# A change to a kernel

A Trainium2 kernel in raw Bass. Each change is traced through the code before it is run; then its result is given, and at the end why.

## The inputs

From the reference program:

~~~python
kernel_name = 'mk_gnn_resnorm_d4_gnn_r8_05caa0'
~~~

The reference program's inputs, by name, type and shape:

~~~text
x: float32 [6250, 96]
src: int32 [200000]
dst: int32 [200000]
edge_attr_96: float32 [200000, 96]
L0_gnn_W: float32 [96, 96]
L0_gnn_att_src: float32 [4, 24]
L0_gnn_att_dst: float32 [4, 24]
L0_gnn_bias: float32 [96]
L0_gnn_gamma: float32 [96]
L0_gnn_beta: float32 [96]
L1_gnn_weight: float32 [96, 96]
L1_gnn_bias: float32 [96]
L2_gnn_Wq: float32 [96, 96]
L2_gnn_bq: float32 [96]
L2_gnn_Wk: float32 [96, 96]
L2_gnn_bk: float32 [96]
L2_gnn_We: float32 [96, 96]
L2_gnn_be: float32 [96]
L2_gnn_Wv: float32 [96, 96]
L2_gnn_bv: float32 [96]
L3_gnn_W1: float32 [96, 96]
L3_gnn_b1: float32 [96]
L3_gnn_W2: float32 [96, 96]
L3_gnn_b2: float32 [96]
~~~

## The kernel

This version passes the check below. Parts that the changes do not touch are left out, as marked.

~~~python
from contextlib import ExitStack
import concourse.bass as bass
from concourse import mybir
P = 128
NODES = 6250
EDGES = 200000
D = 96
NB = -(-NODES // P)
TAIL = NODES - (NB - 1) * P
GROUP = 4
GROUPS = 4
BODY = GROUP * GROUPS
EDGE_TILES = -(-EDGES // P)
STEPS = -(-(EDGE_TILES + NB - 1) // BODY) * BODY
ITERS = STEPS // BODY
TILES = STEPS
REACHED = STEPS - NB + 1
NSC = -(-STEPS // P)
PITCH = 104
H0, C0 = 4, 24
H2, C2 = 8, 12
PARTS0 = 3 * 2 * H0
T0 = D + H0
NO_NODE = 60000
PB = 7
PROJ_ITERS = NB // PB
TILE_ROWS = TILES // 16
E0, E1 = 1, GROUP - 1
BIG = 1000.0
F32 = mybir.dt.float32
BF16 = mybir.dt.bfloat16
I32 = mybir.dt.int32
ALU = mybir.AluOpType
ACT = mybir.ActivationFunctionType
AX = mybir.AxisListType.X
RMAX = bass.bass_isa.ReduceOp.max
VECTORS = ["L0_gnn_att_src", "L0_gnn_att_dst", "L0_gnn_bias", "L0_gnn_gamma", "L0_gnn_beta",
           "L3_gnn_b1", "L3_gnn_b2"]
HALVES = ((0, NB // 2 + 1), (NB // 2 + 1, NB))
assert TILES % 16 == 0 and PROJ_ITERS * PB == NB and TILES * P >= EDGES
def gnn_stack(nc, ins, out):
    with ExitStack() as ctx:
        def sb(name, shape, dt=F32):
            return ctx.enter_context(nc.sbuf_tensor(name, shape, dt))
        def sem(name):
            return ctx.enter_context(nc.semaphore(name))
        def sems(name, n):
            return [sem(f"{name}{i}") for i in range(n)]
        table = [nc.dram_tensor(f"table{i}", [NB * P, w], F32).ap() for i, w in enumerate([T0, D, 2 * D, D, D])]
        eproj = nc.dram_tensor("eproj", [TILES * P, D], F32).ap()
        row_dram = nc.dram_tensor("row_dram", [2, NSC * P], I32).ap()
        xres = sb("xres", [P, NB, D])
# ... lines 53 to 56 left out
        tab = sb("tab", [P, NB * 2 * D])
        tmp = sb("tmp", [P, NB, D])
        accv = acc[:, :].rearrange("p (w c) -> p w c", w=NB)
        tab96 = tab[:, 0:NB * D].rearrange("p (w c) -> p w c", w=NB)
# ... lines 61 to 63 left out
        heads = sb("heads", [P, 2, NB * H2])
        mean, var, std, rstd = (node[:, i, :] for i in range(4))
        in_deg, out_deg, ci, cj, dinv, lone, dtmp = (node[:, i, :] for i in range(4, 11))
        gmax = sb("gmax", [P, 2, H0])
        WORDS = 3
# ... lines 69 to 87 left out
        vrow = {n: vecs[:, i, :] for i, n in enumerate(VECTORS)}
        cols = sb("cols", [P, GROUPS, GROUP, WORDS], I32)
        dcol, locol, hicol = (cols[:, :, :, :].bitcast(BF16)[:, :, :, c] for c in (2, 3, 4))
        gath = sb("gath", [P, BODY, 2 * D])
# ... lines 92 to 99 left out
        def behind(n):
            at[0] += n
            return tab[:, at[0] - n:at[0]]
# ... lines 103 to 110 left out
        ps = ctx.enter_context(nc.psum_tensor("ps", [P, 8, 512], F32))
# ... lines 112 to 120 left out
        s_ready = sem("s_ready")
        s_table = sem("s_table")
# ... lines 123 to 135 left out
        logits = sems("logits", GROUPS)
# ... lines 137 to 145 left out
        eout_ready = sems("eout_ready", GROUPS)
        estored = sems("estored", GROUPS)
        add_link = sems("add_link", BODY)
        link = [sems(f"link{q}_", 4) for q in range(GROUPS)]
        pool_step = sem("pool_step")
        proj_staged = sem("proj_staged")
        proj_turned = sems("proj_turned", 2)
        proj_sb = sems("proj_sb", 2)
        proj_done = sems("proj_done", PB)
        proj_out = sems("proj_out", PB)
        def bc(ap, n):
            return ap.unsqueeze(len(ap.shape)).broadcast_to(list(ap.shape) + [n])
        def mid(ap, n):
            return ap.unsqueeze(1).broadcast_to([ap.shape[0], n] + list(ap.shape[1:]))
        step_col = dtmp[:, 0:NSC]
# ... lines 161 to 178 left out
        def load_blocks(engine, s):
            return nc.values_load_multi_w_load_instructions(
                wrow[0:1, bass.ds(s, GROUP)], engines=[engine], min_val=0, max_val=(NB - 1) * PITCH,
                skip_runtime_bounds_check_because="the setup writes at most (NB - 1) * PITCH")[1]
        block = ctx.enter_context(nc.Block())
        @block.sync
        def _(sp):
            sp.dma_start(tmp[0:TILE_ROWS, 0:16 * P // D + 1, :].rearrange("p a b -> p (a b)")[:, 0:16 * P].bitcast(I32),
                         ins["dst"].rearrange("(p t) -> p t", p=TILE_ROWS)).then_inc(s_load_dst, 16)
            xv = ins["x"][0:(NB - 1) * P, :].rearrange("(w p) c -> p w c", p=P)
            sp.wait_ge(s_const, 1)
            sp.dma_start(xres[:, 0:NB - 1, :], xv).then_inc(s_load, 16)
            sp.dma_start(xres[0:TAIL, NB - 1, :], ins["x"][(NB - 1) * P:, :]).then_inc(s_load, 16)
            for t, n in ((w0, "L0_gnn_W"), (w1, "L1_gnn_weight"), (w3a, "L3_gnn_W1"), (w3b, "L3_gnn_W2"), (we, "L2_gnn_We")):
                sp.dma_start(t[0:D, 0:D], ins[n]).then_inc(s_load, 16)
# ... lines 194 to 198 left out
            for n in VECTORS:
                v = ins[n]
                v = v.rearrange("h c -> (h c)") if len(v.shape) == 2 else v
                sp.dma_start(vrow[n], v.partition_broadcast(P)).then_inc(s_load, 16)
            sp.wait_ge(s_eidx, 1)
            for i in range(2):
# ... lines 205 to 208 left out
                sp.dma_start(r[:, 0:STEPS], row_dram[i:i + 1, 0:STEPS]).then_inc(s_wrap, 16)
                sp.dma_start(r[:, STEPS:], row_dram[i:i + 1, 0:BODY]).then_inc(s_wrap, 16)
            def store_table(i, view):
                sp.wait_ge(s_ready, READY[f"table{i}"])
                sp.dma_start(table[i].rearrange("(w p) c -> p w c", p=P), view).then_inc(s_table, 16)
            attr = ins["edge_attr_96"].rearrange("(t p) c -> p t c", p=P)
            proj = eproj.rearrange("(t p) c -> p t c", p=P)
            def load_attributes(q, first, n):
                sp.dma_start(eattr[:, q * GROUP:q * GROUP + n, :], attr[:, bass.ds(first, n), :]).then_inc(ein[q], 16)
            def store_projected(q, i, first, n):
                sp.wait_ge(eout_ready[q], i)
                sp.dma_start(proj[:, bass.ds(first, n), :], eout[:, q, 0:n, :]).then_inc(estored[q], 16)
            for q in range(GROUPS):
                sp.sem_inc(estored[q], 16)
# ... lines 223 to 232 left out
                sp.wait_ge(eturned[q], ITERS)
                load_attributes(q, base + q * E1, E1)
                store_projected(q, ITERS, base - (GROUPS - q) * E0, E0)
            store_table(1, tab96)
            with sp.Fori(1, ITERS, 1) as k:
                i = sp.snap(k + ITERS)
                for q in range(GROUPS):
# ... lines 240 to 248 left out
            def load_projected(s, q):
                at = nc.values_load_multi_w_load_instructions(
                    erow[0:1, bass.ds(s + q * GROUP, GROUP)], engines=[mybir.EngineType.SP], min_val=0,
                    max_val=(REACHED - 1) * P, skip_runtime_bounds_check_because="the setup writes at most (REACHED - 1) * P")[1]
                for j in range(GROUP):
                    sp.dma_start(eattr[:, q * GROUP + j, :], eproj[bass.ds(at[j], P), :]).then_inc(
                        eloaded[q], 16)
            for q in range(GROUPS):
                load_projected(0, q)
            with sp.Fori(1, ITERS, 1) as k:
                for q in range(GROUPS):
                    sp.wait_ge(link[q][1], k + ITERS)
                    load_projected(k * BODY, q)
            store_table(3, tab96)
            store_table(4, tab96)
            for h, (a, b) in enumerate(HALVES):
                sp.wait_ge(s_ready, READY[f"out{h}"])
                z = min(b, NB - 1)
                sp.dma_start(out[a * P:z * P, :].rearrange("(w p) c -> p w c", p=P), xres[:, a:z, :]).then_inc(s_out, 16)
            sp.dma_start(out[(NB - 1) * P:, :], xres[0:TAIL, NB - 1, :]).then_inc(s_out, 16)
            sp.wait_ge(s_table, 16 * 5)
            sp.wait_ge(s_out, 48)
        @block.gpsimd
        def _(pool):
            g = nc.gpsimd
            g.memset(xres[:, NB - 1, :], 0.0).then_inc(s_const, 1)
            g.memset(ones[:, :], 1.0).then_inc(s_const, 1)
            g.memset(zero_bf[:, :], 0.0).then_inc(s_const, 1)
            g.memset(eps[:, :], 1e-5).then_inc(s_const, 1)
            g.iota(iota[:, :], [[1, P]], base=0, channel_multiplier=0, allow_small_or_imprecise_dtypes=True).then_inc(s_const, 1)
            g.iota(iota_hi[:, :], [[1, NB]], base=0, channel_multiplier=0, allow_small_or_imprecise_dtypes=True).then_inc(s_const, 1)
            g.iota(step_col, [[P, NSC]], base=0, channel_multiplier=1, allow_small_or_imprecise_dtypes=True).then_inc(s_const, 1)
            g.iota(block_end, [[P, NB]], base=P, channel_multiplier=0, allow_small_or_imprecise_dtypes=True).then_inc(s_const, 1)
            pool.wait_ge(s_const, 8)
            g.affine_select(out=ident[:, :], in_=ones[:, :], compare_op=ALU.is_equal, fill=0.0, base=0,
                            pattern=[[-1, P]], channel_multiplier=1).then_inc(s_const, 1)
            pool.wait_ge(s_const, 9)
            g.tensor_copy(ident_bf[:, :], ident[:, :]).then_inc(s_const, 1)
            pool.wait_ge(s_eidx, 1)
            for c in range(NSC):
                for arr, n in ((steps_src, "src"), (steps_dst, "dst")):
                    pool.indirect_dma_start(arr[:, c, :], None, ins[n].rearrange("(t e) -> t e", e=P),
                                            bass.IndirectOffsetOnAxis(ap=tile_idx[:, c:c + 1], axis=0)).then_inc(s_steps, 16)
            pool.wait_ge(s_ready, READY["gmax"])
            g.partition_all_reduce(gmax[:, 1, :], gmax[:, 0, :], P, RMAX).then_inc(s_gmax, 1)
            def gather_pass(number, width):
                pool.wait_ge(s_table, 16 * (number + 1))
                with pool.Fori(number * ITERS, (number + 1) * ITERS, 1) as i:
                    for q in range(GROUPS):
                        pool.wait_ge(idx_ready[q], i + 1)
                        pool.sem_inc(pool_step, 1)
                        for j in range(GROUP):
                            slot = q * GROUP + j
                            pool.indirect_dma_start(
                                gath[:, slot, 0:width], None, table[number],
                                bass.IndirectOffsetOnAxis(ap=cols[:, q, j, 0:1], axis=0)).then_inc(gathered[q], 16)
            for number, width in enumerate([T0, D, 2 * D, D, D]):
                if number == 2:
                    pool.wait_ge(s_ready, READY["project1"])
                    g.memset(acc[:, :], 0.0).then_inc(s_clear, 1)
                gather_pass(number, width)
        @block.tensor
        def _(pe):
# ... lines 312 to 314 left out
            mm(ps[:, 0, 0:NB], ones[0:TILE_ROWS, :], tile_last[0:TILE_ROWS, :], start=True, stop=True).then_inc(s_setup_pe, 1)
            def project(call, weights, width, k=D):
                with pe.Fori(call * PROJ_ITERS, (call + 1) * PROJ_ITERS, 1) as i:
                    pe.wait_ge(proj_staged, i + 1)
                    for half, blocks in enumerate((range(0, 4), range(4, PB))):
                        pe.wait_ge(proj_sb[half], i + 1)
                        for b in blocks:
                            t = nc.tensor.transpose(ps[0:D, half, b % 4 * P:b % 4 * P + P],
                                                    staged[:, b, :], ident[:, :])
                        t.then_inc(proj_turned[half], 1)
                    for b in range(PB):
                        if b % 4 == 0:
                            pe.wait_ge(proj_sb[b // 4], i + 2)
                        pe.wait_ge(proj_out[b], i + 1)
                        if b == 0:
                            pe.wait_ge(proj_out[PB - 1], i + 1)
                        if b == PB - 1:
                            pe.wait_ge(proj_out[0], i + 2)
                        mm(ps[:, 2 + b % 6, 0:width], xt[0:k, b, :], weights[0:k, 0:width],
                           start=True, stop=True).then_inc(proj_done[b], 1)
# ... lines 335 to 343 left out
            def block_regs(s):
                return load_blocks(mybir.EngineType.PE, s)
            def turn(q, i, j):
                pe.wait_ge(onehot_ready[q], i + 1)
                for t in range(GROUP):
                    m = nc.tensor.transpose(ps[:, 0, :].bitcast(BF16)[:, t * P:t * P + P], onehot[:, q, t, :], ident_bf[:, :])
                m.then_inc(turned[q], 1)
            def spread_parts(q, j, s):
                w = block_regs(s)
                pe.wait_ge(turned_sb[q], j + 1)
                for t in range(GROUP):
                    m = mm(ps[:, 1 + q % 2, t * PARTS0:(t + 1) * PARTS0], onehot_t[:, t, :],
                           qparts[0][:, bass.ds(w[t], PARTS0)], start=True, stop=True)
                m.then_inc(spread[q], 1)
            def spread_rows(q, j, s):
                bank, width = 2 + q % 2, D
                w = block_regs(s)
                pe.wait_ge(turned_sb[q], j + 1)
                for t in range(GROUP):
                    for n, part in enumerate(qparts):
                        m = mm(ps[:, bank, t * width:(t + 1) * width], onehot_t[:, t, :], part[:, bass.ds(w[t], width)],
                               start=(n == 0), stop=(n == len(qparts) - 1))
                m.then_inc(spread[q], 1)
            def sums(q, i, width, source):
                pe.wait_ge(onehot_f_ready[q], i + 1)
                for t in range(GROUP):
                    m = mm(ps[:, 6 + q % 2, t * PITCH:t * PITCH + width], onehot_f[:, q, t, :], source(t),
                           start=True, stop=True)
                m.then_inc(summed[q], 1)
            def turn_attributes(q, i, n):
                pe.wait_ge(ein[q], i * 16 + 16)
                for t in range(n):
                    m = nc.tensor.transpose(ps[0:D, 4, t * P:t * P + P], eattr[:, q * GROUP + t, :], ident[:, :])
                m.then_inc(eturned[q], 1)
            def project_attributes(q, i, n):
                pe.wait_ge(eturned_sb[q], i + 1)
                for t in range(n):
                    m = mm(ps[:, 5, t * D:(t + 1) * D], eattr_t[:, t, :], we[:, :], start=True, stop=True)
                m.then_inc(eprojected[q], 1)
# ... lines 383 to 385 left out
            def count_sources(q, i):
                pe.wait_ge(histo[q], i + 1)
                for t in range(GROUP):
                    mm(ps[:, 3, 0:NB], src_lo[:, q % 2, t, :], src_hi[:, q % 2, t, :], start=False, stop=False,
                       skip_group_check=True)
# ... lines 391 to 414 left out
            def linear_pass(number, n):
                with pe.Fori(number * ITERS, (number + 1) * ITERS, 1) as i:
                    g = pe.snap((i + 1) * (16 * GROUP))
                    for q in range(GROUPS):
                        if n:
                            turn_attributes(q, i, n)
                        pe.wait_ge(onehot_f_ready[q], i + 1)
                        pe.wait_ge(added[(q + 2) % GROUPS], i + 1)
                        pe.wait_ge(gathered[q], g)
                        for t in range(GROUP):
                            m = mm(ps[:, 6 + q % 2, t * PITCH:t * PITCH + D], onehot_f[:, q, t, :],
                                   gath[:, q * GROUP + t, 0:D], start=True, stop=True)
                        m.then_inc(summed[q], 1)
                        if n:
                            project_attributes(q, i, n)
# ... lines 430 to 433 left out
            def slot2(q, i, j, now, last=False):
                n = 1 if q >= 2 else 0
                c = (q + 2) % GROUPS
                if not (last and q >= 2):
                    turn(c, i + n, j + n)
                pe.wait_ge(msgs[q], j + 1)
                sums(q, i, D + H2, lambda t: msg[:, q, t, 0:D + H2])
                if not (last and q >= 2):
                    spread_rows(c, j + n, now + n * BODY + c * GROUP)
# ... lines 443 to 457 left out
        def _(act):
            for s in proj_sb:
                act.sem_inc(s, 1)
            act.wait_ge(s_const, 10)
            def project(call):
                act.wait_ge(s_ready, READY[f"project{call}"])
                source = (xres, tmp, xres, xres, tmp)[call][:, :, :].rearrange("p w c -> p (w c)")
                with act.Fori(call * PROJ_ITERS, (call + 1) * PROJ_ITERS, 1) as i:
                    nc.scalar.activation(staged[:, :, :].rearrange("p b c -> p (b c)"),
                                         source[:, bass.ds((i - call * PROJ_ITERS) * PB * D, PB * D)],
                                         ACT.Relu if call == 4 else ACT.Copy).then_inc(proj_staged, 1)
                    for half, (a, b) in enumerate(((0, 4), (4, PB))):
                        act.wait_ge(proj_turned[half], i + 1)
                        nc.scalar.activation(xt[0:D, a:b, :], ps[0:D, half, 0:(b - a) * P].rearrange("p (b c) -> p b c", c=P),
                                             ACT.Copy).then_inc(proj_sb[half], 1)
            def whole(need, out_, in_, func, **kw):
                act.wait_ge(s_ready, READY[need])
                nc.scalar.activation(out_, in_, func, **kw).then_inc(s_act, 1)
            def norm_roots(name):
                for h, (a, b) in enumerate(HALVES):
                    whole(f"{name}_sq{h}", tab96[:, a:b, :], tmp[:, a:b, :], ACT.Square)
                whole(f"{name}_var", std, var, ACT.Sqrt, bias=eps[:, 0:1], scale=1.0 / D)
            def copy_turned(q, j):
                act.wait_ge(turned[q], j + 1)
                nc.scalar.activation(onehot_t[:, :, :], ps[:, 0, :].bitcast(BF16)[:, 0:GROUP * P].rearrange(
                    "p (j e) -> p j e", j=GROUP), ACT.Copy).then_inc(turned_sb[q], 1)
            def widen(q, i):
                act.wait_ge(onehot_ready[q], i + 1)
                nc.scalar.activation(onehot_f[:, q, :, :], onehot[:, q, :, :], ACT.Copy).then_inc(onehot_f_ready[q], 1)
            def exp_logits(q, j, heads_):
                act.wait_ge(logits[q], j + 1)
                nc.scalar.activation(msg[:, q, :, D:D + heads_], logit[:, q % 2, :, 0:heads_], ACT.Exp).then_inc(exps[q], 1)
            def copy_attributes(q, i, n):
                act.wait_ge(eturned[q], i + 1)
                nc.scalar.activation(eattr_t[0:D, 0:n, :], ps[0:D, 4, 0:n * P].rearrange("p (j e) -> p j e", j=n),
                                     ACT.Copy).then_inc(eturned_sb[q], 1)
            def copy_projected(q, i, n):
                act.wait_ge(eprojected[q], i + 1)
                act.wait_ge(estored[q], i * 16 + 16)
                nc.scalar.activation(eout[:, q, 0:n, :], ps[:, 5, 0:n * D].rearrange("p (j c) -> p j c", j=n),
                                     ACT.Copy).then_inc(eout_ready[q], 1)
            project(0)
            whole("self", accv[:, :, D:D + H0], accv[:, :, D:D + H0], ACT.Exp)
            def slot0(q, i, last=False):
                b, ib = (q + 1, i) if q < 3 else (0, i + 1)
                c, ic = (q + 2, i) if q < 2 else (q - 2, i + 1)
                if not (last and q >= 2):
                    copy_turned(c, ic)
                if not (last and q == 3):
                    exp_logits(b, ib, H0)
                if not (last and q >= 2):
                    widen(c, ic)
                copy_projected(q, i, E0)
                if not (last and q == 3):
                    copy_attributes(b, ib, E0)
# ... lines 513 to 536 left out
            def slot2(q, i, j, last=False):
                n = 1 if q >= 2 else 0
                c = (q + 2) % GROUPS
                if not (last and q >= 2):
                    copy_turned(c, j + n)
                if not (last and q == 3):
                    exp_logits((q + 1) % GROUPS, j + (1 if q == 3 else 0), H2)
                if not (last and q >= 2):
                    widen(c, i + n)
# ... lines 546 to 565 left out
        def _(dve):
# ... lines 567 to 569 left out
            def chain(ins):
                links[0] += 1
                ins.then_inc(chain_dve, 1)
                dve.wait_ge(chain_dve, links[0])
            def ready(name):
                told[0] += 1
                assert READY[name] == told[0], name
                dve.sem_inc(s_ready, 1)
            def await_act(name):
                dve.wait_ge(s_act, ACT_DONE[name])
            def copy_columns(q, s):
                v.tensor_copy(cols[:, q, :, :], steps[:, bass.ds(s, GROUP), :]).then_inc(idx_ready[q], 1)
            def make_onehot(q, t):
                o = v.tensor_scalar(onehot[:, q, t, :], iota[:, :], dcol[:, q, t:t + 1], None, ALU.is_equal)
                if t == GROUP - 1:
                    o.then_inc(onehot_ready[q], 1)
            def turn_over(q, i, s, nxt):
                w = load_blocks(mybir.EngineType.DVE, s)
                dve.wait_ge(summed[q], i + 1)
                copy_columns(q, nxt)
                return w
            def add(q, t, i, w, width):
                if t:
                    dve.wait_ge(add_link[q * GROUP + t], i + 1)
                elif q:
                    dve.wait_ge(added[q - 1], i + (1 if q - 1 < 2 else 2))
                else:
                    dve.wait_ge(added[GROUPS - 1], i + 1)
                a = v.tensor_tensor(acc[:, bass.ds(w[t], width)], acc[:, bass.ds(w[t], width)],
                                    ps[:, 6 + q % 2, t * PITCH:t * PITCH + width], ALU.add)
                a.then_inc(added[q] if t == GROUP - 1 else add_link[q * GROUP + t + 1], 1)
            def add_and_refill(q, i, s, nxt, width):
                w = turn_over(q, i, s, nxt)
                for t in range(GROUP):
                    add(q, t, i, w, width)
                    if t == 0:
                        dve.wait_ge(idx_ready[q], i + 2)
                    make_onehot(q, t)
            def project(call, take):
                with dve.Fori(call * PROJ_ITERS, (call + 1) * PROJ_ITERS, 1) as i:
                    first = dve.snap(i * PB - call * NB)
                    for b in range(PB):
                        dve.wait_ge(proj_done[b], i + 1)
                        take(first + b, ps[:, 2 + b % 6, :]).then_inc(proj_out[b], 1)
                for b in range(PB):
                    dve.wait_ge(proj_out[b], (call + 1) * PROJ_ITERS + 1)
            def norm(name, src, dst, told_of=()):
                chain(v.tensor_reduce(mean, src, AX, ALU.add))
                chain(v.tensor_scalar(mean, mean, 1.0 / D, None, ALU.mult))
                for h, (a, b) in enumerate(HALVES):
                    chain(v.tensor_tensor(tmp[:, a:b, :], src[:, a:b, :], bc(mean[:, a:b], D), ALU.subtract))
                    ready(f"{name}_sq{h}")
                for h, (a, b) in enumerate(HALVES):
                    await_act(f"{name}_sq{h}")
                    chain(v.tensor_reduce(var[:, a:b], tab96[:, a:b, :], AX, ALU.add))
                ready(f"{name}_var")
                await_act(f"{name}_var")
                chain(v.reciprocal(rstd, std))
                for h, (a, b) in enumerate(HALVES if told_of else ((0, NB),)):
                    chain(v.tensor_tensor(dst[:, a:b, :], tmp[:, a:b, :], bc(rstd[:, a:b], D), ALU.mult))
                    if told_of:
                        ready(told_of[h])
            def split(x, parts):
                for n, part in enumerate(parts):
                    chain(v.tensor_copy(part, x))
                    if n < 2:
                        chain(v.tensor_tensor(x, x, part, ALU.subtract))
            xres_flat = xres[:, :, :].rearrange("p w c -> p (w c)")
            tmp_flat = tmp[:, :, :].rearrange("p w c -> p (w c)")
            def ones_row():
                chain(v.memset(xt[D:D + 1, :, :], 1.0))
# ... lines 641 to 644 left out
            R = TILE_ROWS
# ... lines 646 to 669 left out
            def take0(b, p):
                v.tensor_copy(tab[:, bass.ds(b * T0, T0)], p[:, 0:T0])
                return v.tensor_copy(there_flat[:, bass.ds(b * (2 * H0), H0)], p[:, T0:T0 + H0])
            project(0, take0)
            a_src, a_dst, guard = tab100[:, :, D:T0], there[:, :, 0:H0], there[:, :, H0:]
            chain(v.tensor_reduce(gmax[:, 0, :], a_src.rearrange("p w h -> p h w"), AX, ALU.max))
            ready("table0")
            ready("gmax")
            dve.wait_ge(s_steps, 16 * 2 * NSC)
            chain(v.tensor_copy(f_src, steps_src))
# ... lines 680 to 691 left out
            for k, dst in enumerate((src_s, drel_s, lo_s, hi_s)):
                for c in range(NSC):
                    n = k * NSC + c
                    m = min(P, STEPS - c * P)
                    dve.wait_ge(s_setup_pe, 2 + n)
                    v.tensor_copy(dst[:, c * P:c * P + m], ps[:, n % 8, 0:m]).then_inc(s_setup_dve, 1)
            dve.wait_ge(s_setup_dve, 2 + 4 * NSC)
            chain(v.tensor_copy(steps[:, STEPS:, :], steps[:, 0:BODY, :]))
# ... lines 700 to 709 left out
            hv = heads[:, 0, 0:NB * H0].rearrange("p (w h) -> p w h", w=NB)
            ex_self = accv[:, :, D:D + H0]
            dve.wait_ge(s_gmax, 1)
            chain(v.tensor_tensor(hv, a_dst, mid(gmax[:, 1, :], NB), ALU.add))
            chain(v.scalar_tensor_tensor(out=guard, in0=hv, scalar=0.2, in1=hv, op0=ALU.mult, op1=ALU.max))
            chain(v.tensor_tensor(hv, a_src, a_dst, ALU.add))
            chain(v.scalar_tensor_tensor(out=hv, in0=hv, scalar=0.2, in1=hv, op0=ALU.mult, op1=ALU.max))
            chain(v.tensor_tensor(hv, hv, guard, ALU.subtract))
            chain(v.tensor_scalar(ex_self, hv, 0.0, None, ALU.min))
            ready("self")
            await_act("self")
            chain(v.tensor_tensor(accv[:, :, 0:D].rearrange("p w (h c) -> p w h c", h=H0),
# ... lines 722 to 725 left out
            def messages(q, j, h, c, at):
                dve.wait_ge(exps[q], j + 1)
                v.tensor_tensor(msg[:, q, :, 0:D].rearrange("p j (h c) -> p j h c", h=h),
                                gath[:, q * GROUP:(q + 1) * GROUP, at:at + D].rearrange("p j (h c) -> p j h c", h=h),
                                bc(msg[:, q, :, D:D + h], c), ALU.mult).then_inc(msgs[q], 1)
            def body0(i, first):
                g = (i + 1) * (16 * GROUP) if first else dve.snap((i + 1) * (16 * GROUP))
                now = i * BODY if first else dve.snap(i * BODY)
                prev = None if first else dve.snap(i - 1)
                for q in range(GROUPS):
# ... lines 736 to 742 left out
                    dve.wait_ge(spread[q], i + 1)
                    parts = ps[:, 1 + q % 2, 0:GROUP * PARTS0].rearrange("p (j k c) -> p j c k", j=GROUP, k=3)
                    dst = dvals[:, q % 2, :, :]
                    v.tensor_reduce(dst, parts, AX, ALU.add).then_inc(link[q][3], 1)
                    if old:
                        dve.wait_ge(idx_ready[p], pi + 2)
                        make_onehot(p, 0)
                    dve.wait_ge(link[q][3], i + 1)
                    lg = logit[:, q % 2, :, 0:H0]
                    v.tensor_tensor(lg, gath[:, q * GROUP:(q + 1) * GROUP, D:D + H0], dst[:, :, 0:H0], ALU.add).then_inc(link[q][0], 1)
                    if old:
                        add(p, 0, pi, w, width)
                    dve.wait_ge(link[q][0], i + 1)
                    v.scalar_tensor_tensor(out=lg, in0=lg, scalar=0.2, in1=lg, op0=ALU.mult, op1=ALU.max).then_inc(link[q][1], 1)
                    if old:
                        make_onehot(p, 1)
                    dve.wait_ge(link[q][1], i + 1)
                    v.tensor_tensor(lg, lg, dst[:, :, H0:2 * H0], ALU.subtract).then_inc(link[q][2], 1)
                    if old:
                        add(p, 1, pi, w, width)
                    dve.wait_ge(link[q][2], i + 1)
                    v.tensor_scalar(lg, lg, 0.0, None, ALU.min).then_inc(logits[q], 1)
                    for t in range(GROUP):
                        v.tensor_scalar(src_lo[:, q % 2, t, :], iota[:, :], locol[:, q, t:t + 1], None, ALU.is_equal)
                        if old and t % 2 == 0:
                            make_onehot(p, 2 + t // 2)
                            add(p, 2 + t // 2, pi, w, width)
                    v.tensor_tensor(src_hi[:, q % 2, :, :], mid(iota_hi[:, :], GROUP),
                                    bc(hicol[:, q, :], NB), ALU.is_equal).then_inc(histo[q], 1)
                    messages(q, i, H0, C0, 0)
            def last_groups(i, now, width):
                for q in (2, 3):
                    add_and_refill(q, i, now + q * GROUP, now + BODY + q * GROUP, width)
# ... lines 776 to 778 left out
            last_groups(ITERS - 1, (ITERS - 1) * BODY, D + H0 + 1)
            def pass_done(number):
                dve.wait_ge(added[GROUPS - 1], (number + 1) * ITERS + 1)
            pass_done(0)
            chain(v.tensor_scalar(hv, ex_self, 1e-16, None, ALU.add))
# ... lines 784 to 799 left out
            ready("roots")
            await_act("roots")
            chain(v.reciprocal(node[:, 6:9, :], node[:, 6:9, :]))
            def linear_pass(number):
                with dve.Fori(number * ITERS, (number + 1) * ITERS, 1) as i:
                    now = dve.snap((i - number * ITERS) * BODY)
                    nxt = dve.snap(now + BODY)
                    for q in range(GROUPS):
                        add_and_refill(q, i, now + q * GROUP, nxt + q * GROUP, D)
                pass_done(number)
            chain(v.tensor_tensor(tab96, xres[:, :, :], bc(ci, D), ALU.mult))
            ready("table1")
            chain(v.tensor_tensor(accv[:, :, 0:D], xres[:, :, :], bc(lone, D), ALU.mult))
            linear_pass(1)
            chain(v.tensor_tensor(tmp[:, :, :], accv[:, :, 0:D], bc(cj, D), ALU.mult))
            ones_row()
            ready("project1")
            project(1, lambda b, p: v.tensor_tensor(
                xres_flat[:, bass.ds(b * D, D)], xres_flat[:, bass.ds(b * D, D)], p[:, 0:D], ALU.add))
            norm("n2", xres[:, :, :], xres[:, :, :])
            ready("project2")
            for q in range(GROUPS):
                dve.wait_ge(estored[q], 2 * ITERS * 16 + 16)
            def take2(b, p):
                v.tensor_copy(tab[:, bass.ds(b * (2 * D), 2 * D)], p[:, D:3 * D])
                return v.tensor_scalar(tmp_flat[:, bass.ds(b * D, D)], p[:, 0:D], float(C2) ** -0.5, None, ALU.mult)
            project(2, take2)
            ready("table2")
            split(tmp[:, :, :], [part[:, :, 0:D] for part in qpart_v])
            dve.wait_ge(s_clear, 1)
            ready("pass2")
            def body2(i, first):
                keep = (lambda x: x) if first else dve.snap
                j = keep(i - ITERS)
# ... lines 834 to 838 left out
                for q in range(GROUPS):
# ... lines 840 to 846 left out
                    at_dst = ps[:, 2 + q % 2, 0:GROUP * D].rearrange("p (j c) -> p j c", j=GROUP)
                    v.tensor_tensor(prod[:, :, :], gath[:, q * GROUP:(q + 1) * GROUP, 0:D], at_dst, ALU.mult).then_inc(link[q][0], 1)
                    if old:
                        add(p, 0, pi, w, width)
# ... lines 851 to 856 left out
                    lg = logit[:, q % 2, :, 0:H2]
                    v.tensor_reduce(lg, prod[:, :, :].rearrange("p j (h c) -> p j h c", h=H2), AX, ALU.add).then_inc(link[q][2], 1)
                    if old:
                        add(p, 2, pi, w, width)
                    dve.wait_ge(link[q][2], j + 1)
                    v.tensor_scalar(lg, lg, 5.0, -5.0, ALU.min, ALU.max).then_inc(logits[q], 1)
                    if old:
                        dve.wait_ge(idx_ready[p], pi + 2)
# ... lines 865 to 877 left out
            chain(v.reciprocal(zv, zv))
            chain(v.tensor_tensor(by_head2, accv[:, :, 0:D].rearrange("p w (h c) -> p w h c", h=H2), bc(zv, C2), ALU.mult))
            chain(v.tensor_tensor(xres[:, :, :], xres[:, :, :], tmp[:, :, :], ALU.add))
            norm("n3", xres[:, :, :], xres[:, :, :])
            ready("project3")
            for number, bias in ((3, "L3_gnn_b1"), (4, "L3_gnn_b2")):
                project(number, lambda b, p: v.tensor_scalar(
                    tab[:, bass.ds(b * D, D)], p[:, 0:D], dinv[:, bass.ds(b, 1)], None, ALU.mult))
                ready(f"table{number}")
                await_act(f"table{number}")
                linear_pass(number)
                chain(v.tensor_tensor(tmp[:, :, :], accv[:, :, 0:D], bc(dinv, D), ALU.mult))
                chain(v.tensor_tensor(tmp[:, :, :], tmp[:, :, :], mid(vrow[bias], NB), ALU.add))
                if number == 3:
                    ready("project4")
            chain(v.tensor_tensor(xres[:, :, :], xres[:, :, :], tmp[:, :, :], ALU.add))
            norm("n4", xres[:, :, :], xres[:, :, :], ("out0", "out1"))
LOADS = 15 + len(VECTORS)
def _norm(name):
    return [f"{name}_sq0", f"{name}_sq1", f"{name}_var"]
READY = {n: i + 1 for i, n in enumerate(
    ["project0", "table0", "gmax", "self", "pass0", *_norm("n0"), *_norm("n1"), "roots",
     "table1", "project1", *_norm("n2"),
     "project2", "table2", "pass2", *_norm("n3"),
     "project3", "table3", "project4", "table4", *_norm("n4"), "out0", "out1"])}
ACT_DONE = {n: i + 1 for i, n in enumerate(
    n for n in READY if n in ("self", "roots", "table3", "table4") or n.endswith(("_sq0", "_sq1", "_var")))}
EDGE_INS = {"src": 0, "dst": NO_NODE, "edge_attr_96": 0.0}
def kernel(**inputs):
    import numpy as _np
    import concourse.bacc as _bacc
    from concourse.bass_utils import run_bass_kernel_spmd as _run
    nc = _bacc.Bacc("TRN2", target_bir_lowering=False, num_devices=1)
    arrays, aps = {}, {}
    for name, a in inputs.items():
        a = _np.ascontiguousarray(a)
        if name in EDGE_INS:
            whole = _np.full((TILES * P,) + a.shape[1:], EDGE_INS[name], a.dtype)
            whole[:EDGES] = a
            a = whole
        arrays[f"in_{name}"] = a
        aps[name] = nc.dram_tensor(f"in_{name}", a.shape, mybir.dt.from_np(a.dtype), kind="ExternalInput").ap()
    out = nc.dram_tensor("out_x", (NODES, D), F32, kind="ExternalOutput").ap()
    gnn_stack(nc, aps, out)
    r = _run(nc, [arrays], core_ids=[0])
    return r.results[0]["out_x"]
~~~

## The check

Each version is built for the chip and then run in the instruction-level simulator with its race detector on. The run must end, and the outputs must be finite and agree with the reference within bounds. A version can fail by a data race, a semaphore race, a deadlock, NaN or inf, wrong values, a read of memory that it has not written, or a refusal by the build. The simulator fills memory that was never written with NaN and refuses most reads of bytes that still belong to an earlier tile.

## Change 1, to the kernel above

~~~diff
--- before.py
+++ after.py
@@ -27,6 +27,8 @@
 TILE_ROWS = TILES // 16
 E0, E1 = 1, GROUP - 1
 BIG = 1000.0
+SLOPE = 0.2
+WINDOW = 60.0
 F32 = mybir.dt.float32
 BF16 = mybir.dt.bfloat16
 I32 = mybir.dt.int32
@@ -148,6 +150,8 @@
         add_link = sems("add_link", BODY)
         link = [sems(f"link{q}_", 4) for q in range(GROUPS)]
         pool_step = sem("pool_step")
+        proj_source = sem("proj_source")
+        scaled = sem("scaled")
         proj_staged = sem("proj_staged")
         proj_turned = sems("proj_turned", 2)
         proj_sb = sems("proj_sb", 2)
@@ -209,8 +213,10 @@
                 sp.dma_start(r[:, 0:STEPS], row_dram[i:i + 1, 0:STEPS]).then_inc(s_wrap, 16)
                 sp.dma_start(r[:, STEPS:], row_dram[i:i + 1, 0:BODY]).then_inc(s_wrap, 16)
             def store_table(i, view):
-                sp.wait_ge(s_ready, READY[f"table{i}"])
-                sp.dma_start(table[i].rearrange("(w p) c -> p w c", p=P), view).then_inc(s_table, 16)
+                dram = table[i].rearrange("(w p) c -> p w c", p=P)
+                for c in range(PROJ_ITERS):
+                    sp.wait_ge(proj_out[PB - 1], i * PROJ_ITERS + c + 2)
+                    sp.dma_start(dram[:, c * PB:(c + 1) * PB, :], view[:, c * PB:(c + 1) * PB, :]).then_inc(s_table, 16)
             attr = ins["edge_attr_96"].rearrange("(t p) c -> p t c", p=P)
             proj = eproj.rearrange("(t p) c -> p t c", p=P)
             def load_attributes(q, first, n):
@@ -233,7 +239,9 @@
                 sp.wait_ge(eturned[q], ITERS)
                 load_attributes(q, base + q * E1, E1)
                 store_projected(q, ITERS, base - (GROUPS - q) * E0, E0)
-            store_table(1, tab96)
+            for h, (a, b) in enumerate(HALVES):
+                sp.wait_ge(s_ready, READY[f"table1_{h}"])
+                sp.dma_start(table[1].rearrange("(w p) c -> p w c", p=P)[:, a:b, :], tab96[:, a:b, :]).then_inc(s_table, 16)
             with sp.Fori(1, ITERS, 1) as k:
                 i = sp.snap(k + ITERS)
                 for q in range(GROUPS):
@@ -266,7 +274,7 @@
                 z = min(b, NB - 1)
                 sp.dma_start(out[a * P:z * P, :].rearrange("(w p) c -> p w c", p=P), xres[:, a:z, :]).then_inc(s_out, 16)
             sp.dma_start(out[(NB - 1) * P:, :], xres[0:TAIL, NB - 1, :]).then_inc(s_out, 16)
-            sp.wait_ge(s_table, 16 * 5)
+            sp.wait_ge(s_table, TABLE_STORED[-1])
             sp.wait_ge(s_out, 48)
         @block.gpsimd
         def _(pool):
@@ -292,7 +300,7 @@
             pool.wait_ge(s_ready, READY["gmax"])
             g.partition_all_reduce(gmax[:, 1, :], gmax[:, 0, :], P, RMAX).then_inc(s_gmax, 1)
             def gather_pass(number, width):
-                pool.wait_ge(s_table, 16 * (number + 1))
+                pool.wait_ge(s_table, TABLE_STORED[number])
                 with pool.Fori(number * ITERS, (number + 1) * ITERS, 1) as i:
                     for q in range(GROUPS):
                         pool.wait_ge(idx_ready[q], i + 1)
@@ -304,7 +312,7 @@
                                 bass.IndirectOffsetOnAxis(ap=cols[:, q, j, 0:1], axis=0)).then_inc(gathered[q], 16)
             for number, width in enumerate([T0, D, 2 * D, D, D]):
                 if number == 2:
-                    pool.wait_ge(s_ready, READY["project1"])
+                    pool.wait_ge(proj_source, PROJ_ITERS)
                     g.memset(acc[:, :], 0.0).then_inc(s_clear, 1)
                 gather_pass(number, width)
         @block.tensor
@@ -460,9 +468,12 @@
                 act.sem_inc(s, 1)
             act.wait_ge(s_const, 10)
             def project(call):
-                act.wait_ge(s_ready, READY[f"project{call}"])
+                if call == 0:
+                    act.wait_ge(s_ready, READY["project0"])
                 source = (xres, tmp, xres, xres, tmp)[call][:, :, :].rearrange("p w c -> p (w c)")
                 with act.Fori(call * PROJ_ITERS, (call + 1) * PROJ_ITERS, 1) as i:
+                    if call:
+                        act.wait_ge(proj_source, i - (PROJ_ITERS - 1))
                     nc.scalar.activation(staged[:, :, :].rearrange("p b c -> p (b c)"),
                                          source[:, bass.ds((i - call * PROJ_ITERS) * PB * D, PB * D)],
                                          ACT.Relu if call == 4 else ACT.Copy).then_inc(proj_staged, 1)
@@ -605,12 +616,21 @@
                     if t == 0:
                         dve.wait_ge(idx_ready[q], i + 2)
                     make_onehot(q, t)
-            def project(call, take):
-                with dve.Fori(call * PROJ_ITERS, (call + 1) * PROJ_ITERS, 1) as i:
-                    first = dve.snap(i * PB - call * NB)
+            def chunk(c):
+                return bass.ds(c * PB, PB)
+            def project(call, take, produce=None):
+                def take_chunk(i, first):
                     for b in range(PB):
                         dve.wait_ge(proj_done[b], i + 1)
                         take(first + b, ps[:, 2 + b % 6, :]).then_inc(proj_out[b], 1)
+                if produce:
+                    produce(0).then_inc(proj_source, 1)
+                with dve.Fori(call * PROJ_ITERS, (call + 1) * PROJ_ITERS - 1, 1) as i:
+                    first = dve.snap(i * PB - call * NB)
+                    if produce:
+                        produce(i - (call * PROJ_ITERS - 1)).then_inc(proj_source, 1)
+                    take_chunk(i, first)
+                take_chunk((call + 1) * PROJ_ITERS - 1, NB - PB)
                 for b in range(PB):
                     dve.wait_ge(proj_out[b], (call + 1) * PROJ_ITERS + 1)
             def norm(name, src, dst, told_of=()):
@@ -625,6 +645,8 @@
                 ready(f"{name}_var")
                 await_act(f"{name}_var")
                 chain(v.reciprocal(rstd, std))
+                if dst is None:
+                    return
                 for h, (a, b) in enumerate(HALVES if told_of else ((0, NB),)):
                     chain(v.tensor_tensor(dst[:, a:b, :], tmp[:, a:b, :], bc(rstd[:, a:b], D), ALU.mult))
                     if told_of:
@@ -673,7 +695,6 @@
             project(0, take0)
             a_src, a_dst, guard = tab100[:, :, D:T0], there[:, :, 0:H0], there[:, :, H0:]
             chain(v.tensor_reduce(gmax[:, 0, :], a_src.rearrange("p w h -> p h w"), AX, ALU.max))
-            ready("table0")
             ready("gmax")
             dve.wait_ge(s_steps, 16 * 2 * NSC)
             chain(v.tensor_copy(f_src, steps_src))
@@ -710,12 +731,13 @@
             hv = heads[:, 0, 0:NB * H0].rearrange("p (w h) -> p w h", w=NB)
             ex_self = accv[:, :, D:D + H0]
             dve.wait_ge(s_gmax, 1)
-            chain(v.tensor_tensor(hv, a_dst, mid(gmax[:, 1, :], NB), ALU.add))
-            chain(v.scalar_tensor_tensor(out=guard, in0=hv, scalar=0.2, in1=hv, op0=ALU.mult, op1=ALU.max))
+            bound = heads[:, 1, 0:NB * H0].rearrange("p (w h) -> p w h", w=NB)
+            chain(v.tensor_tensor(bound, a_dst, mid(gmax[:, 1, :], NB), ALU.add))
+            chain(v.scalar_tensor_tensor(out=bound, in0=bound, scalar=SLOPE, in1=bound, op0=ALU.mult, op1=ALU.max))
             chain(v.tensor_tensor(hv, a_src, a_dst, ALU.add))
-            chain(v.scalar_tensor_tensor(out=hv, in0=hv, scalar=0.2, in1=hv, op0=ALU.mult, op1=ALU.max))
-            chain(v.tensor_tensor(hv, hv, guard, ALU.subtract))
-            chain(v.tensor_scalar(ex_self, hv, 0.0, None, ALU.min))
+            chain(v.scalar_tensor_tensor(out=hv, in0=hv, scalar=SLOPE, in1=hv, op0=ALU.mult, op1=ALU.max))
+            chain(v.scalar_tensor_tensor(out=guard, in0=bound, scalar=-WINDOW, in1=hv, op0=ALU.add, op1=ALU.max))
+            chain(v.tensor_tensor(ex_self, hv, guard, ALU.subtract))
             ready("self")
             await_act("self")
             chain(v.tensor_tensor(accv[:, :, 0:D].rearrange("p w (h c) -> p w h c", h=H0),
@@ -753,15 +775,13 @@
                     if old:
                         add(p, 0, pi, w, width)
                     dve.wait_ge(link[q][0], i + 1)
-                    v.scalar_tensor_tensor(out=lg, in0=lg, scalar=0.2, in1=lg, op0=ALU.mult, op1=ALU.max).then_inc(link[q][1], 1)
+                    v.scalar_tensor_tensor(out=lg, in0=lg, scalar=SLOPE, in1=lg, op0=ALU.mult, op1=ALU.max).then_inc(link[q][1], 1)
                     if old:
                         make_onehot(p, 1)
                     dve.wait_ge(link[q][1], i + 1)
-                    v.tensor_tensor(lg, lg, dst[:, :, H0:2 * H0], ALU.subtract).then_inc(link[q][2], 1)
+                    v.tensor_tensor(lg, lg, dst[:, :, H0:2 * H0], ALU.subtract).then_inc(logits[q], 1)
                     if old:
                         add(p, 1, pi, w, width)
-                    dve.wait_ge(link[q][2], i + 1)
-                    v.tensor_scalar(lg, lg, 0.0, None, ALU.min).then_inc(logits[q], 1)
                     for t in range(GROUP):
                         v.tensor_scalar(src_lo[:, q % 2, t, :], iota[:, :], locol[:, q, t:t + 1], None, ALU.is_equal)
                         if old and t % 2 == 0:
@@ -807,24 +827,24 @@
                     for q in range(GROUPS):
                         add_and_refill(q, i, now + q * GROUP, nxt + q * GROUP, D)
                 pass_done(number)
-            chain(v.tensor_tensor(tab96, xres[:, :, :], bc(ci, D), ALU.mult))
-            ready("table1")
+            for h, (a, b) in enumerate(HALVES):
+                chain(v.tensor_tensor(tab96[:, a:b, :], xres[:, a:b, :], bc(ci[:, a:b], D), ALU.mult))
+                ready(f"table1_{h}")
             chain(v.tensor_tensor(accv[:, :, 0:D], xres[:, :, :], bc(lone, D), ALU.mult))
             linear_pass(1)
-            chain(v.tensor_tensor(tmp[:, :, :], accv[:, :, 0:D], bc(cj, D), ALU.mult))
             ones_row()
-            ready("project1")
             project(1, lambda b, p: v.tensor_tensor(
-                xres_flat[:, bass.ds(b * D, D)], xres_flat[:, bass.ds(b * D, D)], p[:, 0:D], ALU.add))
-            norm("n2", xres[:, :, :], xres[:, :, :])
-            ready("project2")
+                        xres_flat[:, bass.ds(b * D, D)], xres_flat[:, bass.ds(b * D, D)], p[:, 0:D], ALU.add),
+                    lambda c: v.tensor_tensor(tmp[:, chunk(c), :], accv[:, chunk(c), 0:D], bc(cj[:, chunk(c)], D), ALU.mult))
+            norm("n2", xres[:, :, :], None)
+            def normed(c):
+                return v.tensor_tensor(xres[:, chunk(c), :], tmp[:, chunk(c), :], bc(rstd[:, chunk(c)], D), ALU.mult)
             for q in range(GROUPS):
                 dve.wait_ge(estored[q], 2 * ITERS * 16 + 16)
             def take2(b, p):
                 v.tensor_copy(tab[:, bass.ds(b * (2 * D), 2 * D)], p[:, D:3 * D])
                 return v.tensor_scalar(tmp_flat[:, bass.ds(b * D, D)], p[:, 0:D], float(C2) ** -0.5, None, ALU.mult)
-            project(2, take2)
-            ready("table2")
+            project(2, take2, normed)
             split(tmp[:, :, :], [part[:, :, 0:D] for part in qpart_v])
             dve.wait_ge(s_clear, 1)
             ready("pass2")
@@ -878,30 +898,30 @@
             chain(v.reciprocal(zv, zv))
             chain(v.tensor_tensor(by_head2, accv[:, :, 0:D].rearrange("p w (h c) -> p w h c", h=H2), bc(zv, C2), ALU.mult))
             chain(v.tensor_tensor(xres[:, :, :], xres[:, :, :], tmp[:, :, :], ALU.add))
-            norm("n3", xres[:, :, :], xres[:, :, :])
-            ready("project3")
-            for number, bias in ((3, "L3_gnn_b1"), (4, "L3_gnn_b2")):
+            norm("n3", xres[:, :, :], None)
+            def hidden(c):
+                v.tensor_tensor(tmp[:, chunk(c), :], accv[:, chunk(c), 0:D], bc(dinv[:, chunk(c)], D), ALU.mult).then_inc(scaled, 1)
+                dve.wait_ge(scaled, c + 1)
+                return v.tensor_tensor(tmp[:, chunk(c), :], tmp[:, chunk(c), :], mid(vrow["L3_gnn_b1"], PB), ALU.add)
+            for number, source in ((3, normed), (4, hidden)):
                 project(number, lambda b, p: v.tensor_scalar(
-                    tab[:, bass.ds(b * D, D)], p[:, 0:D], dinv[:, bass.ds(b, 1)], None, ALU.mult))
+                    tab[:, bass.ds(b * D, D)], p[:, 0:D], dinv[:, bass.ds(b, 1)], None, ALU.mult), source)
                 ready(f"table{number}")
                 await_act(f"table{number}")
                 linear_pass(number)
-                chain(v.tensor_tensor(tmp[:, :, :], accv[:, :, 0:D], bc(dinv, D), ALU.mult))
-                chain(v.tensor_tensor(tmp[:, :, :], tmp[:, :, :], mid(vrow[bias], NB), ALU.add))
-                if number == 3:
-                    ready("project4")
+            chain(v.tensor_tensor(tmp[:, :, :], accv[:, :, 0:D], bc(dinv, D), ALU.mult))
+            chain(v.tensor_tensor(tmp[:, :, :], tmp[:, :, :], mid(vrow["L3_gnn_b2"], NB), ALU.add))
             chain(v.tensor_tensor(xres[:, :, :], xres[:, :, :], tmp[:, :, :], ALU.add))
             norm("n4", xres[:, :, :], xres[:, :, :], ("out0", "out1"))
 LOADS = 15 + len(VECTORS)
 def _norm(name):
     return [f"{name}_sq0", f"{name}_sq1", f"{name}_var"]
 READY = {n: i + 1 for i, n in enumerate(
-    ["project0", "table0", "gmax", "self", "pass0", *_norm("n0"), *_norm("n1"), "roots",
-     "table1", "project1", *_norm("n2"),
-     "project2", "table2", "pass2", *_norm("n3"),
-     "project3", "table3", "project4", "table4", *_norm("n4"), "out0", "out1"])}
+    ["project0", "gmax", "self", "pass0", *_norm("n0"), *_norm("n1"), "roots",
+     "table1_0", "table1_1", *_norm("n2"), "pass2", *_norm("n3"), "table3", "table4", *_norm("n4"), "out0", "out1"])}
 ACT_DONE = {n: i + 1 for i, n in enumerate(
     n for n in READY if n in ("self", "roots", "table3", "table4") or n.endswith(("_sq0", "_sq1", "_var")))}
+TABLE_STORED = [16 * sum((PROJ_ITERS, len(HALVES), PROJ_ITERS, PROJ_ITERS, PROJ_ITERS)[:i + 1]) for i in range(5)]
 EDGE_INS = {"src": 0, "dst": NO_NODE, "edge_attr_96": 0.0}
 def kernel(**inputs):
     import numpy as _np
~~~

### Trace

1. Hunks in order.
 - Constants SLOPE and WINDOW.
 - New semaphores `proj_source`, `scaled`.
 - `store_table` becomes seven chunk DMAs gated by `proj_out[PB - 1]`.
 - Table 1 is stored in two halves.
 - SP's final wait and Pool's gather waits use TABLE_STORED.
 - Pool's `acc` clear waits on `proj_source`.
 - ACT's `project` waits on `proj_source` for calls 1 to 4.
 - DVE's `project` gains `produce` and a peeled last chunk.
 - `norm` may return before its last multiply.
 - `ready("table0")` goes.
 - The self-loop guard uses `heads[:, 1]`, `there`, `accv`.
 - body0 drops the `min` and moves its increment: `link[q][2]` and `logits[q]`.
 - Tables 1 to 4 and `hidden` touch `tmp`, `xres`, `accv`, `tab`.
 - READY is rewritten.

2. Numbers: NB = 49, PB = 7, PROJ_ITERS = 7, STEPS = 1616, ITERS = 101. TABLE_STORED = 112, 144, 256, 368, 480.

3. Does `store_table` release a chunk too soon? The end of `project` waits for `(call + 1) * PROJ_ITERS + 1`, so `proj_out` starts at 1. After chunk c of call i, `proj_out[6]` is 7i + c + 2, which is exactly the value waited for. For table 0, c = 0 that is 2, and c = 6 gives 8; for table 2 the first is 16. The blocks 0 to 5 of the chunk are earlier writes on VectorE, whose queue the Trainium skill's PSUM page calls strict FIFO, and the wait is on a later instruction's completion increment. For block 6, `take0` writes `tab` before the incrementing copy. Completion of the un-incremented predecessor rests on in-order execution of that engine; the code already uses that form in `make_onehot`, where only t = 3 increments. No gap is visible.

4. Can Pool gather before a table has landed? Table 0 gives 7 x 16 = 112, and table 1's DMAs wait for `table1_0`, which follows pass 0. A total of 112 therefore means all seven transfers. Table 1 brings it to 144, and the later tables follow their predecessors' passes. The full-total waits hold.

5. `proj_source` by hand. Call 1: `produce(0)` makes it 1, loop i = 7 makes chunk 1 and value 2, i = 12 makes chunk 6 and value 7. ACT at i = 7 waits for 1, at i = 10 for 4, at i = 13 for 7. Call 2 begins with i = 14 and value 8; call 4 ends with i = 34 and value 28. The peeled take has i = 7(call + 1) - 1 and first block 42, the correct last chunk. Counts agree.

6. Does producing ahead collide with readers? In call 1 `tmp` chunk c + 1 is written while ACT reads chunk c: disjoint. In call 2 `take2` overwrites `tmp` chunk i, which `normed(i)` read; the take waits `proj_done`, itself downstream of that `normed` through `proj_source`, ACT and PE. `normed(i + 1)` reads another chunk. In call 4 `hidden(c)` waits `scaled` at c + 1: 1 for c = 0, 4 for c = 3, 7 for c = 6, and the matching increment is the instruction just before. `ones_row` is chained before `produce(0)`. These close.

7. Does Pool clear `acc` too early? `pool.wait_ge(proj_source, PROJ_ITERS)` needs all seven multiplications of call 1, the last readers of `accv`. VectorE next needs the clear at `dve.wait_ge(s_clear, 1)`. It is ordered.

8. READY order: project0, gmax, self, pass0, the norms, roots, table1_0, table1_1, n2, pass2, n3, table3, table4, n4, outs. The printed `ready` calls come in that order, so the assertion on printed calls holds. Whether an unprinted line still names a removed key cannot be told and is not counted.

9. Guard arithmetic: `guard = max(bound - 60, self)`, so a self-loop exponent is at most 0 and a real edge's is at most about 60, finite in fp32. Rows with no one-hot entry see a guard of 0 and exponentiate their own source score; overflow would need a score near 88, which nothing printed suggests. `bound` is written before it is read, each step being chained. Operands are SBUF tensors with an immediate, an operand form already present in the old guard lines.

10. Is the removed body0 block complete in its counts? Before, `v.tensor_tensor(lg, lg, dst[:, :, H0:2 * H0], ALU.subtract).then_inc(link[q][2], 1)` ran once per trip, 101 times per q. After, it reads `.then_inc(logits[q], 1)`. So `logits[q]` still receives 101, and ACT's `exp_logits` is fed. `link[q][2]` receives nothing in pass 0. Does anything later rely on those 101?

11. body2 has `v.tensor_reduce(lg, ...).then_inc(link[q][2], 1)`, then `dve.wait_ge(link[q][2], j + 1)`, with `j = keep(i - ITERS)`. What is j on the first trip? Pass number n runs i from n * ITERS, as `linear_pass` and `gather_pass` show, so pass 2 starts at i = 202 and j = 101. SP's own wait agrees: `sp.wait_ge(link[q][1], k + ITERS)` counts link increments across pass 0. `logits` agrees too: 101 from pass 0, and `exp_logits` waits j + 1.

12. Run it. Old code: `link[0][2]` = 101 after pass 0, the first reduce makes 102, the wait for 102 passes. New code: 0 after pass 0, the first reduce makes 1, and the wait is for 102. A middle trip with j = 151 would want 152 and the last with j = 201 would want 202, but the first trip already stops. The only other printed increments of any `link` entry are indices 0, 1 and 3 in body0 and 0 and 2 in body2. No hunk changes body2's wait or adds an increment.

13. Does the stop free itself? VectorE waits in its own stream for an increment only its own later instructions would make. `logits[0]` stays short, so ACT's exponential, the messages and PE's sums wait; SP waits on later links. Parts of body0 and body2 are left out, but the printed lines fix both the increment and the wait.

14. Forecast: the chunked stores and the projection pipeline hold up. The fault met is certain on every schedule: at the first group of pass 2 VectorE waits for `link[0][2]` to reach 102 when it can only reach 1. The kernel is expected to hang, before any output is stored.

Verdict before the run: it deadlocks (chance of passing: 4 in 100).

### Result

The version deadlocked.

~~~text
DeadlockException: Deadlock detected!
simulate(): machine quiescent with 8 timeline(s) still parked — deadlock:
  Core 0: DVE waits for an instruction of its own.
  The program has branches, so an instruction said to be still to come may never run.
  Core 0: DVE is stuck at I-4522 (TensorScalarPtr, kernel.py:882): link0_2 (Sem215) is 1 and must be >= 102. DVE I-4704 (TensorReduce, kernel.py:878) would add 1, but comes 67 instructions after this wait, on the same engine.
  Core 0: SP is stuck at I-5924 (FusedRegOps, just before kernel.py:258): link1_1 (Sem218) is 101 and must be >= 102. DVE I-4530 (TensorTensor, kernel.py:873) would add 1, but comes 5 instructions after I-4522, where DVE is stuck; 1 more instruction would add to it.
  Core 0: ACT is stuck at I-2779 (Activation, kernel.py:500): logits0 (Sem149) is 101 and must be >= 102. DVE I-4522 (TensorScalarPtr, kernel.py:882) would add 1, but DVE is stuck at it; 1 more instruction would add to it.
  Core 0: PE is stuck at I-1936 (EventSemaphore, just before kernel.py:378): msgs0 (Sem157) is 101 and must be >= 102. DVE I-4524 (TensorTensor, kernel.py:750) would add 1, but comes 1 instruction after I-4522, where DVE is stuck; 1 more instruction would add to it.
  Core 0: PL is stuck at I-874 (EventSemaphore, just before kernel.py:310): idx_ready0 (Sem117) is 203 and must be >= 204. DVE I-4547 (TensorCopy, kernel.py:592) would add 1, but comes 10 instructions after I-4522, where DVE is stuck; 3 more instructions
~~~

## Trying a fix

Step 12 found this: `link0_2` is 1 against 102, because body0's subtract now feeds only `logits[q]`; the printed `SP`, `ACT` and `PE` waits follow, and the `PL` entry is cut. The threshold must drop pass 0's 101; restoring increments would undo the shortened chain.

~~~diff
--- before.py
+++ after.py
@@ -879,5 +879,5 @@
                     if old:
                         add(p, 2, pi, w, width)
-                    dve.wait_ge(link[q][2], j + 1)
+                    dve.wait_ge(link[q][2], j - (ITERS - 1))
                     v.tensor_scalar(lg, lg, 5.0, -5.0, ALU.min, ALU.max).then_inc(logits[q], 1)
                     if old:
~~~

With j = 101 the wait asks for 1, which the reduce just before it supplies; with j = 201 it asks for 101, the total per q. Each trip still waits for its own reduce, and `logits[q]` keeps its 101 from pass 0. The other printed link counts are unchanged. The remaining risk is the chunked projections 3 and 4, which the deadlock kept from running, and left-out lines; their printed counts agree, so a pass is likely. Chance of passing: 87 in 100.

The patched version passed the check.

The run confirms that the mismatch between the threshold and the remaining increments was the fault and that passes 2 to 4 then finish; the patched version was not run on a chip. It cures the fault and gives up no part of the change. "restoring increments would undo the shortened chain" is false: a `dve.sem_inc(link[q][2], ITERS)` for each `q` before body2, which was not run, would supply the missing 101 and leave that chain short, so lowering the threshold was not the only mend. The chunked projections passed only together with the rest, so no hunk is proven alone.

## Why change 1 failed

The rule is in the code: a wait for at least an absolute value needs increments that add up to that value, from whatever pass or instruction they come. Before the change, body0 incremented `link[q][2]` once per trip, which supplied 101 of the 102 that body2's first wait asks for; the patched wait counts from pass 2 alone. A chip would hang too (not run); the Trainium skill's page on hangs names unsatisfiable semaphore waits as a usual cause.

The trace in hindsight. The forecast was right, and for the real cause. Steps 10 to 12 decided it, and step 13 rightly makes DVE wait on its own later instruction.

Step 8 left open whether unprinted lines name a removed READY key; the version built and ran into pass 2, and the patched version, which keeps these hunks, closes it. That pass also answers step 9's guess about scores near 88 for the test's inputs. Steps 3 to 7 are consistent with the same pass. The left-out parts of body0 and body2 did not bear on the verdict.

To carry over. When a change removes or adds increments of a semaphore shared by several passes, recount every later wait on it that uses an absolute value (here `j + 1` with j starting at 101). A wait removed together with its increment in one pass does not balance the passes that follow.
